# A change to a kernel

A Trainium2 kernel in Tile for eight cores. Each change is traced through the code before it is run; then its result is given, and at the end why.

## The kernel

This version passes the check below.

~~~python
import concourse.bass as bass
import concourse.tile as tile
from concourse import mybir
from concourse.masks import make_identity
BF = mybir.dt.bfloat16
F32 = mybir.dt.float32
U32 = mybir.dt.uint32
ALU = mybir.AluOpType
AF = mybir.ActivationFunctionType
D = 192
I = 384
NS = 16
R = 48
T = 64
TOK = 128
HID = 512
E = 8
EPS = 1e-5
def input_shard_spec():
    return {"x": (("core_a", "core_b", "hbm"), None, None, None)}
def _windows(src2d, rows):
    return [src2d[0:rows, 0:128], src2d[0:rows, 64:192]]
def kernel(tc, ins, outs):
    nc = tc.nc
    x = ins["x"]
    proj_w, proj_b, pos = ins["L0_tok_proj_w"], ins["L0_tok_proj_b"], ins["L0_tok_pos_emb"]
    in_proj_w, conv_w, conv_b = ins["L0_attn_in_proj_w"], ins["L0_attn_conv_w"], ins["L0_attn_conv_b"]
    x_proj_w, dt_proj_w, dt_proj_b = ins["L0_attn_x_proj_w"], ins["L0_attn_dt_proj_w"], ins["L0_attn_dt_proj_b"]
    A_log, Dp, out_proj_w = ins["L0_attn_A_log"], ins["L0_attn_D"], ins["L0_attn_out_proj_w"]
    alpha, fg = ins["L0_attn_alpha"], ins["L0_attn_feature_gating"]
    gate_w = ins["L0_ffn_gate_w"]
    w1, w2, w3 = ins["L0_ffn_w1"], ins["L0_ffn_w2"], ins["L0_ffn_w3"]
    ws1, ws2, ws3 = ins["L0_ffn_ws1"], ins["L0_ffn_ws2"], ins["L0_ffn_ws3"]
    out = outs[0]
    with (
        tc.sbuf_pool(name="const", bufs=1) as cp,
        tc.sbuf_pool(name="work", bufs=1) as wp,
        tc.sbuf_pool(name="rot", bufs=3) as rp,
        tc.psum_pool(name="psA", bufs=3) as pbig,
        tc.psum_pool(name="psB", bufs=2) as pgen,
    ):
        def big(name):
            return pbig.tile([128, 2, 512], F32, name=name, tag="big")
        def gen(name, shape, dt=F32):
            return pgen.tile(shape, dt, name=name, tag="gen")
        xs = wp.tile([64, 8, 8, 16], BF, name="xs")
        nc.sync.dma_start(out=xs[:].rearrange("r p w q -> r (p w q)"), in_=x[:, :, :, :].rearrange("b c h w -> (b c h w)").rearrange("(r f) -> r f", f=1024))
        projT = cp.tile([128, 4, D], BF, name="projT")
        nc.sync.dma_start_transpose(out=projT[:], in_=proj_w[:, :])
        inT = cp.tile([128, 2, 2 * I], BF, name="inT")
        for j, win in enumerate(_windows(in_proj_w, 2 * I)):
            nc.sync.dma_start_transpose(out=inT[:, j:j + 1, :], in_=win)
        posb = cp.tile([65, D], BF, name="posb")
        nc.gpsimd.dma_start(out=posb[0:64, :], in_=pos[0])
        nc.gpsimd.dma_start(out=posb[64:65, :], in_=proj_b[None, :])
        def chan(src, name, extra=None):
            shape = [128, 3] + ([extra] if extra else [])
            t = cp.tile(shape, BF, name=name)
            if extra:
                nc.scalar.dma_start(out=t[:], in_=src.rearrange("(c p) k -> p c k", p=128))
            else:
                nc.gpsimd.dma_start(out=t[:], in_=src.rearrange("(c p) -> p c", p=128))
            return t
        cw_s = chan(conv_w[:, 0, :], "cw_s", 4)
        alog_s = chan(A_log[:, :], "alog_s", NS)
        dtw_s = chan(dt_proj_w[:, :], "dtw_s", R)
        xpn = cp.tile([R, I], BF, name="xpn")
        nc.scalar.dma_start(out=xpn[:], in_=x_proj_w[0:R, :])
        cb_s = chan(conv_b[:], "cb_s")
        dtb_s = chan(dt_proj_b[:], "dtb_s")
        al_s = chan(alpha[:], "al_s")
        d_s = chan(Dp[:], "d_s")
        fg_s = chan(fg[:], "fg_s")
        gw_s = cp.tile([E, D], BF, name="gw_s")
        nc.gpsimd.dma_start(out=gw_s[:], in_=gate_w[:, :])
        xpT = cp.tile([128, 3, R + 2 * NS], BF, name="xpT")
        nc.sync.dma_start_transpose(out=xpT[:], in_=x_proj_w[:, :])
        outT = cp.tile([128, 3, D], BF, name="outT")
        nc.sync.dma_start_transpose(out=outT[:], in_=out_proj_w[:, :])
        def load_pair(a_t, srcs):
            for j in range(2):
                nc.sync.dma_start_transpose(out=a_t[:, j:j + 1, :], in_=srcs[j])
        w1T, w3T, w2T = [], [], []
        sT1 = cp.tile([128, 2, HID], BF, name="sT1")
        load_pair(sT1, _windows(ws1, HID))
        sT3 = cp.tile([128, 2, HID], BF, name="sT3")
        load_pair(sT3, _windows(ws3, HID))
        sT2 = cp.tile([128, 4, D], BF, name="sT2")
        nc.sync.dma_start_transpose(out=sT2[:], in_=ws2[:, :])
        G = 2
        w1f = w1.rearrange("e h d -> (e h) d")
        w3f = w3.rearrange("e h d -> (e h) d")
        w2f = w2.rearrange("e d h -> (e d) h")
        for g in range(E // G):
            t1 = cp.tile([128, 2, G * HID], BF, name=f"t1_{g}")
            t3 = cp.tile([128, 2, G * HID], BF, name=f"t3_{g}")
            t2 = cp.tile([128, 4, G * D], BF, name=f"t2_{g}")
            load_pair(t1, _windows(w1f[g * G * HID:(g + 1) * G * HID], G * HID))
            load_pair(t3, _windows(w3f[g * G * HID:(g + 1) * G * HID], G * HID))
            nc.sync.dma_start_transpose(out=t2[:], in_=w2f[g * G * D:(g + 1) * G * D])
            for i in range(G):
                w1T.append(t1[:, :, i * HID:(i + 1) * HID])
                w3T.append(t3[:, :, i * HID:(i + 1) * HID])
                w2T.append(t2[:, :, i * D:(i + 1) * D])
        w1T.append(sT1[:]); w3T.append(sT3[:]); w2T.append(sT2[:])
        ident = cp.tile([128, 128], BF, name="ident")
        make_identity(nc, ident[:])
        sel = cp.tile([65, 128], BF, name="sel")
        nc.vector.memset(sel[:], 1.0)
        nc.vector.tensor_copy(out=sel[0:64, 0:64], in_=ident[0:64, 0:64])
        nc.vector.tensor_copy(out=sel[0:64, 64:128], in_=ident[0:64, 0:64])
        csel = cp.tile([NS, NS, 128], BF, name="csel")
        nc.vector.tensor_copy(out=csel[:], in_=ident[0:NS, 0:NS].unsqueeze(2).to_broadcast([NS, NS, 128]))
        iota_i = cp.tile([128, E], mybir.dt.int32, name="iota_i")
        nc.gpsimd.iota(iota_i[:], pattern=[[1, E]], base=0, channel_multiplier=0)
        iota_f = cp.tile([128, E], F32, name="iota_f")
        nc.gpsimd.tensor_copy(out=iota_f[:], in_=iota_i[:])
        xpad = [wp.tile([128, 3, 2, T + 3], BF, name="hidpad")]
        hidpad = xpad[0]
        nc.vector.memset(hidpad[:, :, :, 0:3], 0.0)
        dA_t = []
        for i in range(3):
            t = wp.tile([128, 2 * 8, T], F32, name=f"dA{i}")
            nc.gpsimd.memset(t[:, :, 0:1], 0.0)
            dA_t.append(t)
        Aex = cp.tile([128, 3, NS], F32, name="Aex")
        nc.scalar.activation(out=Aex[:], in_=alog_s[:], func=AF.Exp)
        Adiag = cp.tile([128, 3, NS, 128], BF, name="Adiag")
        for c in range(3):
            for n in range(NS):
                eng = nc.vector if c == 0 else nc.gpsimd
                eng.tensor_scalar(out=Adiag[:, c, n, :], in0=ident[:], scalar1=Aex[:, c, n:n + 1], scalar2=None, op0=ALU.mult)
        cw_f = cp.tile([128, 3, 4], F32, name="cw_f")
        nc.vector.tensor_copy(out=cw_f[:], in_=cw_s[:])
        d_f = cp.tile([128, 3], F32, name="d_f")
        nc.vector.tensor_copy(out=d_f[:], in_=d_s[:])
        Cwd = cp.tile([128, 3, 4, 128], BF, name="Cwd")
        Dd = cp.tile([128, 3, 128], BF, name="Dd")
        for c in range(3):
            for k in range(4):
                nc.vector.tensor_scalar(out=Cwd[:, c, k, :], in0=ident[:], scalar1=cw_f[:, c, k:k + 1], scalar2=None, op0=ALU.mult)
            nc.vector.tensor_scalar(out=Dd[:, c, :], in0=ident[:], scalar1=d_f[:, c:c + 1], scalar2=None, op0=ALU.mult)
        mhalf = cp.tile([128, 1], F32, name="mhalf")
        nc.vector.memset(mhalf[:], -0.5)
        xr = wp.tile([64, 8, 8, 16], BF, name="xr")
        nc.vector.tensor_copy(out=xr[:, 0:4].rearrange("r w p q -> r p w q"), in_=xs[:, :, 0:4, :])
        nc.scalar.copy(out=xr[:, 4:8].rearrange("r w p q -> r p w q"), in_=xs[:, :, 4:8, :])
        PTp = gen("PTp", [128, 8, 64], BF)
        for w in range(8):
            nc.tensor.transpose(PTp[:, w, :], xr[:, w].rearrange("r p q -> r (p q)"), ident[0:64, 0:64])
        PT = wp.tile([128, 4, 128], BF, name="PT")
        for j in range(2):
            for h in range(2):
                o = PT[:, 2 * j + h, :].rearrange("f (g w) -> f g w", w=4)
                i_ = PTp[:, j::2, h::2].rearrange("f w g -> f g w")
                if j:
                    nc.scalar.copy(out=o, in_=i_)
                else:
                    nc.vector.tensor_copy(out=o, in_=i_)
        h0p = gen("h0p", [128, D])
        nc.tensor.matmul(h0p[:], lhsT=sel[:], rhs=posb[:], start=True, stop=False)
        for k in range(4):
            nc.tensor.matmul(h0p[:], lhsT=PT[:, k, :], rhs=projT[:, k, :], start=False, stop=(k == 3))
        h0 = wp.tile([128, D], F32, name="h0")
        nc.scalar.copy(out=h0[:], in_=h0p[:])
        def layernorm(src, dst, nm):
            st = wp.tile([128, 6], F32, name="st" + nm)
            nc.vector.bn_stats(out=st[:], in_=src)
            mv = wp.tile([128, 2], F32, name="mv" + nm)
            nc.vector.bn_aggr(out=mv[:], in_=st[:])
            rs = wp.tile([128, 1], F32, name="rs" + nm)
            ve = wp.tile([128, 1], F32, name="ve" + nm)
            nc.vector.tensor_scalar(out=ve[:], in0=mv[:, 1:2], scalar1=EPS, scalar2=None, op0=ALU.add)
            nc.gpsimd.tensor_tensor(out=rs[:], in0=ve[:], in1=mhalf[:], op=ALU.pow)
            nc.vector.tensor_scalar(out=dst, in0=src, scalar1=mv[:, 0:1], scalar2=rs[:], op0=ALU.subtract, op1=ALU.mult)
        def transpose_x(xn, nm):
            p = gen("xTp" + nm, [128, 2, 128], BF)
            nc.tensor.transpose(p[:, 0, :], xn[:, 0:128], ident[:])
            nc.tensor.transpose(p[:, 1, :], xn[:, 64:192], ident[:])
            s = wp.tile([128, 2, 128], BF, name="xT" + nm)
            nc.vector.memset(s[0:64, 1, :], 0.0)
            nc.vector.tensor_copy(out=s[:, 0, :], in_=p[:, 0, :])
            nc.vector.tensor_copy(out=s[64:128, 1, :], in_=p[64:128, 1, :])
            return s
        xn = wp.tile([128, D], BF, name="xn")
        layernorm(h0p[:], xn[:], "1")
        xT = transpose_x(xn, "1")
        hidp = gen("hidp", [128, 3, 128])
        for c in range(3):
            nc.tensor.matmul(hidp[:, c, :], lhsT=inT[:, 0, c * 128:(c + 1) * 128], rhs=xT[:, 0, :], start=True, stop=False)
            nc.tensor.matmul(hidp[:, c, :], lhsT=inT[:, 1, c * 128:(c + 1) * 128], rhs=xT[:, 1, :], start=False, stop=True)
        for c in range(3):
            o = hidpad[:, c, :, 3:3 + T]
            i_ = hidp[:, c, :].rearrange("p (b t) -> p b t", b=2)
            if c == 1:
                nc.vector.tensor_copy(out=o, in_=i_)
            else:
                nc.scalar.copy(out=o, in_=i_)
        convp = gen("convp", [128, 3, 2, T])
        hB = wp.tile([128, 3, 128], BF, name="hB")
        for c in range(3):
            for k in range(4):
                nc.tensor.matmul(convp[:, c, :, :], lhsT=Cwd[:, c, k, :], rhs=hidpad[:, c, :, k:k + T], start=(k == 0), stop=(k == 3))
        for c in range(3):
            nc.scalar.activation(out=hB[:, c, :], in_=convp[:, c].rearrange("p b t -> p (b t)"), func=AF.Silu, bias=cb_s[:, c:c + 1])
        gatep = gen("gatep", [128, 3, 128])
        for c in range(3):
            cc = 3 + c
            nc.tensor.matmul(gatep[:, c, :], lhsT=inT[:, 0, cc * 128:(cc + 1) * 128], rhs=xT[:, 0, :], start=True, stop=False)
            nc.tensor.matmul(gatep[:, c, :], lhsT=inT[:, 1, cc * 128:(cc + 1) * 128], rhs=xT[:, 1, :], start=False, stop=True)
        sg = wp.tile([128, 3, 2, T], BF, name="sg")
        nc.scalar.activation(out=sg[:].rearrange("p c b t -> p c (b t)"), in_=gatep[:], func=AF.Silu)
        nc.gpsimd.tensor_tensor(out=sg[:, :, :, T - 1], in0=sg[:, :, :, T - 1], in1=fg_s[:].unsqueeze(2).to_broadcast([128, 3, 2]), op=ALU.mult)
        dwp = gen("dwp", [R, 3, 128], BF)
        for c in range(3):
            nc.tensor.transpose(dwp[:, c, :], dtw_s[:, c, :], ident[:])
        dwT = cp.tile([R, I], BF, name="dwT")
        nc.scalar.copy(out=dwT[:], in_=dwp[:].rearrange("r c i -> r (c i)"))
        Mdt = cp.tile([128, 3, I], BF, name="Mdt")
        for c in range(3):
            mp = gen("mp", [128, I])
            nc.tensor.matmul(mp[:], lhsT=xpn[:, c * 128:(c + 1) * 128], rhs=dwT[:], start=True, stop=True)
            nc.scalar.copy(out=Mdt[:, c, :], in_=mp[:])
        gwp = gen("gwp", [128, 2, E], BF)
        nc.tensor.transpose(gwp[:, 0, :], gw_s[:, 0:128], ident[0:E, 0:E])
        nc.tensor.transpose(gwp[:, 1, :], gw_s[:, 64:192], ident[0:E, 0:E])
        gwT = cp.tile([128, 2, E], BF, name="gwT")
        nc.scalar.copy(out=gwT[:], in_=gwp[:])
        dtp = gen("dtp", [128, 3, 128])
        for c in range(3):
            for k in range(3):
                nc.tensor.matmul(dtp[:, c, :], lhsT=Mdt[:, k, c * 128:(c + 1) * 128], rhs=hB[:, k, :], start=(k == 0), stop=(k == 2))
        dt = wp.tile([128, 3, 2, T], BF, name="dt")
        for c in range(3):
            nc.scalar.activation(out=dt[:, c].rearrange("p b t -> p (b t)"), in_=dtp[:, c, :], func=AF.Softplus, bias=dtb_s[:, c:c + 1])
        nc.vector.tensor_tensor(out=dt[:, :, :, T - 1], in0=dt[:, :, :, T - 1], in1=al_s[:].unsqueeze(2).to_broadcast([128, 3, 2]), op=ALU.mult)
        u = wp.tile([128, 3, 128], BF, name="u")
        nc.vector.tensor_tensor(out=u[:], in0=dt[:].rearrange("p c b t -> p c (b t)"), in1=hB[:], op=ALU.mult)
        bp = gen("bp", [128, NS])
        for k in range(3):
            nc.tensor.matmul(bp[:], lhsT=hB[:, k, :], rhs=xpT[:, k, R:R + NS], start=(k == 0), stop=(k == 2))
        b_s = wp.tile([128, NS], F32, name="b_s")
        nc.vector.tensor_copy(out=b_s[:], in_=bp[:])
        Bd = wp.tile([128, NS, 128], BF, name="Bd")
        for n in range(NS):
            nc.vector.tensor_scalar(out=Bd[:, n, :], in0=ident[:], scalar1=b_s[:, n:n + 1], scalar2=None, op0=ALU.mult)
        up = gen("up", [128, 3, 128], BF)
        for c in range(3):
            nc.tensor.transpose(up[:, c, :], u[:, c, :], ident[:])
        uT = wp.tile([128, 3, 128], BF, name="uT")
        nc.vector.tensor_copy(out=uT[:], in_=up[:])
        cpp = gen("cpp", [NS, 128])
        for k in range(3):
            nc.tensor.matmul(cpp[:], lhsT=xpT[:, k, R + NS:R + 2 * NS], rhs=hB[:, k, :], start=(k == 0), stop=(k == 2))
        c_s = wp.tile([NS, 128], BF, name="c_s")
        nc.scalar.copy(out=c_s[:], in_=cpp[:])
        Cb = wp.tile([128, NS, 128], BF, name="Cb")
        def emit_C(h):
            t = big("Cp")
            for n in range(8):
                nc.tensor.matmul(t[:, n // 4, (n % 4) * 128:(n % 4 + 1) * 128], lhsT=csel[:, h * 8 + n, :], rhs=c_s[:], start=True, stop=True)
            nc.scalar.copy(out=Cb[:, h * 8:(h + 1) * 8, :].rearrange("p n t -> p (n t)"), in_=t[:].rearrange("p a b -> p (a b)"))
        yB = wp.tile([128, 3, 128], BF, name="yB")
        for c in range(3):
            yp = gen("yp", [128, 128])
            nc.tensor.matmul(yp[:], lhsT=Dd[:, c, :], rhs=hB[:, c, :], start=True, stop=False)
            for h in range(2):
                zt = big("zt")
                for n in range(8):
                    nc.tensor.matmul(zt[:, n // 4, (n % 4) * 128:(n % 4 + 1) * 128], lhsT=Adiag[:, c, h * 8 + n, :],
                                     rhs=dt[:, c].rearrange("p b t -> p (b t)"), start=True, stop=True)
                dA = dA_t[(c * 2 + h) % 3]
                nc.scalar.activation(out=dA[:, :, 1:T], in_=zt[:].rearrange("p a (m t) -> p (a m) t", t=T)[:, :, 1:T], func=AF.Exp, scale=-1.0)
                db = big("db")
                for a in range(2):
                    nc.tensor.matmul(db[:, a, :], lhsT=uT[:, c, :], rhs=Bd[:, h * 8 + a * 4:h * 8 + a * 4 + 4, :].rearrange("p n t -> p (n t)"), start=True, stop=True)
                S = rp.tile([128, 8 * 128], BF, name="S")
                nc.vector.tensor_tensor_scan(out=S[:], data0=dA[:].rearrange("p m t -> p (m t)"), data1=db[:].rearrange("p a b -> p (a b)"),
                                             initial=0.0, op0=ALU.mult, op1=ALU.add)
                if c == 0:
                    emit_C(h)
                pr = rp.tile([128, 8, 128], BF, name="pr")
                eng = nc.gpsimd if (c * 2 + h) in (0, 2) else nc.vector
                eng.tensor_tensor(out=pr[:], in0=S[:].rearrange("p (n t) -> p n t", t=128), in1=Cb[:, h * 8:(h + 1) * 8, :], op=ALU.mult)
                for n in range(8):
                    nc.tensor.matmul(yp[:], lhsT=ident[:], rhs=pr[:, n, :], start=False, stop=(h == 1 and n == 7))
            nc.vector.tensor_tensor(out=yB[:, c, :], in0=yp[:], in1=sg[:, c].rearrange("p b t -> p (b t)"), op=ALU.mult)
        op_ = gen("op_", [128, D])
        for c in range(3):
            nc.tensor.matmul(op_[:], lhsT=yB[:, c, :], rhs=outT[:, c, :], start=(c == 0), stop=(c == 2))
        h2 = wp.tile([128, D], F32, name="h2")
        nc.vector.tensor_tensor(out=h2[:], in0=op_[:], in1=h0[:], op=ALU.add)
        xn2 = wp.tile([128, D], BF, name="xn2")
        layernorm(h2[:], xn2[:], "2")
        x2T = transpose_x(xn2, "2")
        lgp = gen("lgp", [128, E])
        nc.tensor.matmul(lgp[:], lhsT=x2T[:, 0, :], rhs=gwT[:, 0, :], start=True, stop=False)
        nc.tensor.matmul(lgp[:], lhsT=x2T[:, 1, :], rhs=gwT[:, 1, :], start=False, stop=True)
        lg = wp.tile([128, E], F32, name="lg")
        nc.vector.tensor_copy(out=lg[:], in_=lgp[:])
        m8 = wp.tile([128, 8], F32, name="m8")
        nc.vector.max(out=m8[:], in_=lg[:])
        ix = wp.tile([128, 8], U32, name="ix")
        nc.vector.max_index(out=ix[:], in_max=m8[:], in_values=lg[:])
        ixf = wp.tile([128, 2], F32, name="ixf")
        nc.vector.tensor_copy(out=ixf[:], in_=ix[:, 0:2])
        ms = wp.tile([128, 8], F32, name="ms")
        nc.vector.tensor_scalar(out=ms[:], in0=m8[:], scalar1=m8[:, 0:1], scalar2=None, op0=ALU.subtract)
        e8 = wp.tile([128, 8], F32, name="e8")
        zs = wp.tile([128, 1], F32, name="zs")
        nc.scalar.activation(out=e8[:], in_=ms[:], func=AF.Exp, accum_out=zs[:])
        s2 = wp.tile([128, 1], F32, name="s2")
        nc.vector.tensor_tensor(out=s2[:], in0=e8[:, 0:1], in1=e8[:, 1:2], op=ALU.add)
        den = wp.tile([128, 1], F32, name="den")
        nc.vector.scalar_tensor_tensor(out=den[:], in0=zs[:], scalar=1e-20, in1=s2[:], op0=ALU.mult, op1=ALU.add)
        rec = wp.tile([128, 1], F32, name="rec")
        nc.vector.reciprocal(out=rec[:], in_=den[:])
        wt = wp.tile([128, 2], F32, name="wt")
        nc.vector.tensor_scalar(out=wt[:], in0=e8[:, 0:2], scalar1=rec[:], scalar2=None, op0=ALU.mult)
        q0 = wp.tile([128, E], F32, name="q0")
        nc.vector.tensor_scalar(out=q0[:], in0=iota_f[:], scalar1=ixf[:, 0:1], scalar2=wt[:, 0:1], op0=ALU.is_equal, op1=ALU.mult)
        q1 = wp.tile([128, E], F32, name="q1")
        nc.vector.tensor_scalar(out=q1[:], in0=iota_f[:], scalar1=ixf[:, 1:2], scalar2=wt[:, 1:2], op0=ALU.is_equal, op1=ALU.mult)
        cwt = wp.tile([128, E], F32, name="cwt")
        nc.vector.tensor_tensor(out=cwt[:], in0=q0[:], in1=q1[:], op=ALU.add)
        acc = wp.tile([128, D], F32, name="acc")
        mine = wp.tile([128, D], BF, name="mine")
        order = [8] + list(range(8))
        prev = h2
        for oi, e in enumerate(order):
            ab = big("ab")
            for m in range(4):
                ms_ = slice(m * 128, (m + 1) * 128)
                nc.tensor.matmul(ab[:, 0, ms_], lhsT=w1T[e][:, 0, ms_], rhs=x2T[:, 0, :], start=True, stop=False)
                nc.tensor.matmul(ab[:, 0, ms_], lhsT=w1T[e][:, 1, ms_], rhs=x2T[:, 1, :], start=False, stop=True)
            for m in range(4):
                ms_ = slice(m * 128, (m + 1) * 128)
                nc.tensor.matmul(ab[:, 1, ms_], lhsT=w3T[e][:, 0, ms_], rhs=x2T[:, 0, :], start=True, stop=False)
                nc.tensor.matmul(ab[:, 1, ms_], lhsT=w3T[e][:, 1, ms_], rhs=x2T[:, 1, :], start=False, stop=True)
            sl = rp.tile([128, HID], BF, name="sl")
            nc.scalar.activation(out=sl[:], in_=ab[:, 0, :], func=AF.Silu)
            hh = rp.tile([128, HID], BF, name="hh")
            nc.vector.tensor_tensor(out=hh[:], in0=ab[:, 1, :], in1=sl[:], op=ALU.mult)
            yp2 = gen("yp2", [128, D])
            for m in range(4):
                nc.tensor.matmul(yp2[:], lhsT=hh[:, m * 128:(m + 1) * 128], rhs=w2T[e][:, m, :], start=(m == 0), stop=(m == 3))
            dst = mine if oi == 8 else acc
            if e == 8:
                nc.vector.tensor_tensor(out=dst[:], in0=yp2[:], in1=prev[:], op=ALU.add)
            else:
                nc.vector.scalar_tensor_tensor(out=dst[:], in0=yp2[:], scalar=cwt[:, e:e + 1], in1=prev[:], op0=ALU.mult, op1=ALU.add)
            prev = dst
        every = wp.tile([128, 8, D], BF, name="every")
        with tc.collective(replica_groups=[list(range(8))], shared_outs=[every[:]], sems=1) as cc:
            (recv,) = cc.sems
            inc = cc.remote_dma_broadcast_einops(every[:], mine[:], remote_sem=recv, repeat="R p f -> S p R f")
            cc.wait_inc(recv, inc, acquire=[every[:]])
        of = out.rearrange("b n d -> (b n) d").rearrange("(r p) d -> p r d", p=128)
        nc.sync.dma_start(out=of, in_=every[:])
~~~

## The check

Each version is built for the chip and then run in the instruction-level simulator with its race detector on. The run must end, and the outputs must be finite and agree with the reference within bounds. A version can fail by a data race, a semaphore race, a deadlock, NaN or inf, wrong values, a read of memory that it has not written, or a refusal by the build. The simulator fills memory that was never written with NaN and refuses most reads of bytes that still belong to an earlier tile. Tile gives a tile its slot at its first write; tiles of one tag take their slots in the order in which the code first writes them, while other ready work may be reordered; a deadlock over slots is found when the kernel is built.

## Change 1, to the kernel above

~~~diff
--- before.py
+++ after.py
@@ -45,36 +45,38 @@
             return pgen.tile(shape, dt, name=name, tag="gen")
         xs = wp.tile([64, 8, 8, 16], BF, name="xs")
         nc.sync.dma_start(out=xs[:].rearrange("r p w q -> r (p w q)"), in_=x[:, :, :, :].rearrange("b c h w -> (b c h w)").rearrange("(r f) -> r f", f=1024))
+        alog_s = cp.tile([128, 3, NS], BF, name="alog_s")
+        nc.scalar.dma_start(out=alog_s[:], in_=A_log.rearrange("(c p) k -> p c k", p=128))
+        cw_s = cp.tile([128, 3, 4], BF, name="cw_s")
+        nc.scalar.dma_start(out=cw_s[:], in_=conv_w[:, 0, :].rearrange("(c p) k -> p c k", p=128))
+        nc.scalar.preload_act_table_set("natural_log_exp_and_others")
+        ident = cp.tile([128, 128], BF, name="ident")
+        make_identity(nc, ident[:])
+        posb = cp.tile([65, D], BF, name="posb")
+        nc.gpsimd.dma_start(out=posb[0:64, :], in_=pos[0])
+        nc.gpsimd.dma_start(out=posb[64:65, :], in_=proj_b[None, :])
         projT = cp.tile([128, 4, D], BF, name="projT")
         nc.sync.dma_start_transpose(out=projT[:], in_=proj_w[:, :])
         inT = cp.tile([128, 2, 2 * I], BF, name="inT")
         for j, win in enumerate(_windows(in_proj_w, 2 * I)):
             nc.sync.dma_start_transpose(out=inT[:, j:j + 1, :], in_=win)
-        posb = cp.tile([65, D], BF, name="posb")
-        nc.gpsimd.dma_start(out=posb[0:64, :], in_=pos[0])
-        nc.gpsimd.dma_start(out=posb[64:65, :], in_=proj_b[None, :])
-        def chan(src, name, extra=None):
-            shape = [128, 3] + ([extra] if extra else [])
-            t = cp.tile(shape, BF, name=name)
-            if extra:
-                nc.scalar.dma_start(out=t[:], in_=src.rearrange("(c p) k -> p c k", p=128))
-            else:
-                nc.gpsimd.dma_start(out=t[:], in_=src.rearrange("(c p) -> p c", p=128))
+        def chan(eng, src, name):
+            t = cp.tile([128, 3], BF, name=name)
+            eng.dma_start(out=t[:], in_=src.rearrange("(c p) -> p c", p=128))
             return t
-        cw_s = chan(conv_w[:, 0, :], "cw_s", 4)
-        alog_s = chan(A_log[:, :], "alog_s", NS)
-        dtw_s = chan(dt_proj_w[:, :], "dtw_s", R)
+        cb_s = chan(nc.gpsimd, conv_b[:], "cb_s")
+        dtb_s = chan(nc.gpsimd, dt_proj_b[:], "dtb_s")
+        dtw_s = cp.tile([128, 3, R], BF, name="dtw_s")
+        nc.sync.dma_start(out=dtw_s[:], in_=dt_proj_w.rearrange("(c p) k -> p c k", p=128))
         xpn = cp.tile([R, I], BF, name="xpn")
-        nc.scalar.dma_start(out=xpn[:], in_=x_proj_w[0:R, :])
-        cb_s = chan(conv_b[:], "cb_s")
-        dtb_s = chan(dt_proj_b[:], "dtb_s")
-        al_s = chan(alpha[:], "al_s")
-        d_s = chan(Dp[:], "d_s")
-        fg_s = chan(fg[:], "fg_s")
-        gw_s = cp.tile([E, D], BF, name="gw_s")
-        nc.gpsimd.dma_start(out=gw_s[:], in_=gate_w[:, :])
+        nc.sync.dma_start(out=xpn[:], in_=x_proj_w[0:R, :])
         xpT = cp.tile([128, 3, R + 2 * NS], BF, name="xpT")
         nc.sync.dma_start_transpose(out=xpT[:], in_=x_proj_w[:, :])
+        al_s = chan(nc.sync, alpha[:], "al_s")
+        d_s = chan(nc.sync, Dp[:], "d_s")
+        fg_s = chan(nc.sync, fg[:], "fg_s")
+        gw_s = cp.tile([E, D], BF, name="gw_s")
+        nc.sync.dma_start(out=gw_s[:], in_=gate_w[:, :])
         outT = cp.tile([128, 3, D], BF, name="outT")
         nc.sync.dma_start_transpose(out=outT[:], in_=out_proj_w[:, :])
         def load_pair(a_t, srcs):
@@ -87,10 +89,10 @@
         load_pair(sT3, _windows(ws3, HID))
         sT2 = cp.tile([128, 4, D], BF, name="sT2")
         nc.sync.dma_start_transpose(out=sT2[:], in_=ws2[:, :])
-        G = 2
         w1f = w1.rearrange("e h d -> (e h) d")
         w3f = w3.rearrange("e h d -> (e h) d")
         w2f = w2.rearrange("e d h -> (e d) h")
+        G = 4
         for g in range(E // G):
             t1 = cp.tile([128, 2, G * HID], BF, name=f"t1_{g}")
             t3 = cp.tile([128, 2, G * HID], BF, name=f"t3_{g}")
@@ -103,199 +105,247 @@
                 w3T.append(t3[:, :, i * HID:(i + 1) * HID])
                 w2T.append(t2[:, :, i * D:(i + 1) * D])
         w1T.append(sT1[:]); w3T.append(sT3[:]); w2T.append(sT2[:])
-        ident = cp.tile([128, 128], BF, name="ident")
-        make_identity(nc, ident[:])
+        def diag(out, vals, m):
+            nc.gpsimd.affine_select(out=out, in_=vals.unsqueeze(2).to_broadcast([128, m, 128]), compare_op=ALU.is_equal, fill=0.0, base=0,
+                                    pattern=[[0, m], [-1, 128]], channel_multiplier=1)
+        eps_t = cp.tile([128, 1], F32, name="eps_t")
+        nc.vector.memset(eps_t[:], EPS)
+        one_t = cp.tile([128, 1], F32, name="one_t")
+        nc.vector.memset(one_t[:], 1.0)
         sel = cp.tile([65, 128], BF, name="sel")
         nc.vector.memset(sel[:], 1.0)
-        nc.vector.tensor_copy(out=sel[0:64, 0:64], in_=ident[0:64, 0:64])
-        nc.vector.tensor_copy(out=sel[0:64, 64:128], in_=ident[0:64, 0:64])
-        csel = cp.tile([NS, NS, 128], BF, name="csel")
-        nc.vector.tensor_copy(out=csel[:], in_=ident[0:NS, 0:NS].unsqueeze(2).to_broadcast([NS, NS, 128]))
-        iota_i = cp.tile([128, E], mybir.dt.int32, name="iota_i")
-        nc.gpsimd.iota(iota_i[:], pattern=[[1, E]], base=0, channel_multiplier=0)
-        iota_f = cp.tile([128, E], F32, name="iota_f")
-        nc.gpsimd.tensor_copy(out=iota_f[:], in_=iota_i[:])
-        xpad = [wp.tile([128, 3, 2, T + 3], BF, name="hidpad")]
-        hidpad = xpad[0]
+        hidpad = wp.tile([128, 3, 2, T + 3], BF, name="hidpad")
         nc.vector.memset(hidpad[:, :, :, 0:3], 0.0)
+        c_s = wp.tile([128, 128], BF, name="c_s")
+        nc.vector.memset(c_s[:], 0.0)
+        xTs = []
+        for nm in "12":
+            t = wp.tile([128, 2, 128], BF, name="xT" + nm)
+            nc.vector.memset(t[0:64, 1, :], 0.0)
+            xTs.append(t)
         dA_t = []
         for i in range(3):
             t = wp.tile([128, 2 * 8, T], F32, name=f"dA{i}")
-            nc.gpsimd.memset(t[:, :, 0:1], 0.0)
+            nc.vector.memset(t[:, :, 0:1], 0.0)
             dA_t.append(t)
-        Aex = cp.tile([128, 3, NS], F32, name="Aex")
-        nc.scalar.activation(out=Aex[:], in_=alog_s[:], func=AF.Exp)
-        Adiag = cp.tile([128, 3, NS, 128], BF, name="Adiag")
-        for c in range(3):
-            for n in range(NS):
-                eng = nc.vector if c == 0 else nc.gpsimd
-                eng.tensor_scalar(out=Adiag[:, c, n, :], in0=ident[:], scalar1=Aex[:, c, n:n + 1], scalar2=None, op0=ALU.mult)
-        cw_f = cp.tile([128, 3, 4], F32, name="cw_f")
-        nc.vector.tensor_copy(out=cw_f[:], in_=cw_s[:])
-        d_f = cp.tile([128, 3], F32, name="d_f")
-        nc.vector.tensor_copy(out=d_f[:], in_=d_s[:])
-        Cwd = cp.tile([128, 3, 4, 128], BF, name="Cwd")
-        Dd = cp.tile([128, 3, 128], BF, name="Dd")
-        for c in range(3):
-            for k in range(4):
-                nc.vector.tensor_scalar(out=Cwd[:, c, k, :], in0=ident[:], scalar1=cw_f[:, c, k:k + 1], scalar2=None, op0=ALU.mult)
-            nc.vector.tensor_scalar(out=Dd[:, c, :], in0=ident[:], scalar1=d_f[:, c:c + 1], scalar2=None, op0=ALU.mult)
-        mhalf = cp.tile([128, 1], F32, name="mhalf")
-        nc.vector.memset(mhalf[:], -0.5)
+        nc.vector.tensor_copy(out=sel[0:64, :].rearrange("p (a t) -> p a t", a=2), in_=ident[0:64, 0:64].unsqueeze(1).to_broadcast([64, 2, 64]))
         xr = wp.tile([64, 8, 8, 16], BF, name="xr")
         nc.vector.tensor_copy(out=xr[:, 0:4].rearrange("r w p q -> r p w q"), in_=xs[:, :, 0:4, :])
         nc.scalar.copy(out=xr[:, 4:8].rearrange("r w p q -> r p w q"), in_=xs[:, :, 4:8, :])
+        Aex = cp.tile([128, 3, NS], BF, name="Aex")
+        nc.scalar.activation(out=Aex[:], in_=alog_s[:], func=AF.Exp)
+        Cwd = cp.tile([128, 12, 128], BF, name="Cwd")
+        diag(Cwd[:], cw_s[:].rearrange("p c k -> p (c k)"), 12)
+        Adiag = cp.tile([128, 3, NS, 128], BF, name="Adiag")
+        for c in range(3):
+            diag(Adiag[:, c], Aex[:, c, :], NS)
         PTp = gen("PTp", [128, 8, 64], BF)
         for w in range(8):
             nc.tensor.transpose(PTp[:, w, :], xr[:, w].rearrange("r p q -> r (p q)"), ident[0:64, 0:64])
         PT = wp.tile([128, 4, 128], BF, name="PT")
         for j in range(2):
-            for h in range(2):
-                o = PT[:, 2 * j + h, :].rearrange("f (g w) -> f g w", w=4)
-                i_ = PTp[:, j::2, h::2].rearrange("f w g -> f g w")
-                if j:
-                    nc.scalar.copy(out=o, in_=i_)
-                else:
-                    nc.vector.tensor_copy(out=o, in_=i_)
+            o = PT[:, 2 * j:2 * j + 2, :].rearrange("f h (g w) -> f h g w", w=4)
+            i_ = PTp[:, j::2, :].rearrange("f w (g h) -> f h g w", h=2)
+            if j:
+                nc.scalar.copy(out=o, in_=i_)
+            else:
+                nc.vector.tensor_copy(out=o, in_=i_)
+        def embed(p, stop):
+            nc.tensor.matmul(p[:], lhsT=sel[:], rhs=posb[:], start=True, stop=False)
+            for k in range(4):
+                nc.tensor.matmul(p[:], lhsT=PT[:, k, :], rhs=projT[:, k, :], start=False, stop=(stop and k == 3))
         h0p = gen("h0p", [128, D])
-        nc.tensor.matmul(h0p[:], lhsT=sel[:], rhs=posb[:], start=True, stop=False)
-        for k in range(4):
-            nc.tensor.matmul(h0p[:], lhsT=PT[:, k, :], rhs=projT[:, k, :], start=False, stop=(k == 3))
-        h0 = wp.tile([128, D], F32, name="h0")
-        nc.scalar.copy(out=h0[:], in_=h0p[:])
+        embed(h0p, True)
         def layernorm(src, dst, nm):
             st = wp.tile([128, 6], F32, name="st" + nm)
             nc.vector.bn_stats(out=st[:], in_=src)
             mv = wp.tile([128, 2], F32, name="mv" + nm)
             nc.vector.bn_aggr(out=mv[:], in_=st[:])
+            lv = wp.tile([128, 1], F32, name="lv" + nm)
+            nc.scalar.activation(out=lv[:], in_=mv[:, 1:2], func=AF.Ln, bias=eps_t[:])
             rs = wp.tile([128, 1], F32, name="rs" + nm)
-            ve = wp.tile([128, 1], F32, name="ve" + nm)
-            nc.vector.tensor_scalar(out=ve[:], in0=mv[:, 1:2], scalar1=EPS, scalar2=None, op0=ALU.add)
-            nc.gpsimd.tensor_tensor(out=rs[:], in0=ve[:], in1=mhalf[:], op=ALU.pow)
+            nc.scalar.activation(out=rs[:], in_=lv[:], func=AF.Exp, scale=-0.5)
             nc.vector.tensor_scalar(out=dst, in0=src, scalar1=mv[:, 0:1], scalar2=rs[:], op0=ALU.subtract, op1=ALU.mult)
-        def transpose_x(xn, nm):
-            p = gen("xTp" + nm, [128, 2, 128], BF)
+        def transpose_x(xn, i):
+            p = gen(f"xTp{i}", [128, 2, 128], BF)
             nc.tensor.transpose(p[:, 0, :], xn[:, 0:128], ident[:])
             nc.tensor.transpose(p[:, 1, :], xn[:, 64:192], ident[:])
-            s = wp.tile([128, 2, 128], BF, name="xT" + nm)
-            nc.vector.memset(s[0:64, 1, :], 0.0)
+            s = xTs[i]
             nc.vector.tensor_copy(out=s[:, 0, :], in_=p[:, 0, :])
-            nc.vector.tensor_copy(out=s[64:128, 1, :], in_=p[64:128, 1, :])
+            nc.scalar.copy(out=s[64:128, 1, :], in_=p[64:128, 1, :])
             return s
         xn = wp.tile([128, D], BF, name="xn")
         layernorm(h0p[:], xn[:], "1")
-        xT = transpose_x(xn, "1")
+        nc.scalar.preload_act_table_set("silu_and_others")
+        xT = transpose_x(xn, 0)
         hidp = gen("hidp", [128, 3, 128])
         for c in range(3):
-            nc.tensor.matmul(hidp[:, c, :], lhsT=inT[:, 0, c * 128:(c + 1) * 128], rhs=xT[:, 0, :], start=True, stop=False)
-            nc.tensor.matmul(hidp[:, c, :], lhsT=inT[:, 1, c * 128:(c + 1) * 128], rhs=xT[:, 1, :], start=False, stop=True)
+            for j in range(2):
+                nc.tensor.matmul(hidp[:, c, :], lhsT=inT[:, j, c * 128:(c + 1) * 128], rhs=xT[:, j, :], start=(j == 0), stop=(j == 1))
         for c in range(3):
             o = hidpad[:, c, :, 3:3 + T]
             i_ = hidp[:, c, :].rearrange("p (b t) -> p b t", b=2)
             if c == 1:
+                nc.scalar.copy(out=o, in_=i_)
+            else:
                 nc.vector.tensor_copy(out=o, in_=i_)
-            else:
-                nc.scalar.copy(out=o, in_=i_)
-        convp = gen("convp", [128, 3, 2, T])
-        hB = wp.tile([128, 3, 128], BF, name="hB")
-        for c in range(3):
-            for k in range(4):
-                nc.tensor.matmul(convp[:, c, :, :], lhsT=Cwd[:, c, k, :], rhs=hidpad[:, c, :, k:k + T], start=(k == 0), stop=(k == 3))
-        for c in range(3):
-            nc.scalar.activation(out=hB[:, c, :], in_=convp[:, c].rearrange("p b t -> p (b t)"), func=AF.Silu, bias=cb_s[:, c:c + 1])
         gatep = gen("gatep", [128, 3, 128])
         for c in range(3):
             cc = 3 + c
-            nc.tensor.matmul(gatep[:, c, :], lhsT=inT[:, 0, cc * 128:(cc + 1) * 128], rhs=xT[:, 0, :], start=True, stop=False)
-            nc.tensor.matmul(gatep[:, c, :], lhsT=inT[:, 1, cc * 128:(cc + 1) * 128], rhs=xT[:, 1, :], start=False, stop=True)
+            for j in range(2):
+                nc.tensor.matmul(gatep[:, c, :], lhsT=inT[:, j, cc * 128:(cc + 1) * 128], rhs=xT[:, j, :], start=(j == 0), stop=(j == 1))
         sg = wp.tile([128, 3, 2, T], BF, name="sg")
         nc.scalar.activation(out=sg[:].rearrange("p c b t -> p c (b t)"), in_=gatep[:], func=AF.Silu)
-        nc.gpsimd.tensor_tensor(out=sg[:, :, :, T - 1], in0=sg[:, :, :, T - 1], in1=fg_s[:].unsqueeze(2).to_broadcast([128, 3, 2]), op=ALU.mult)
+        convp = big("convp")[:, 0, 0:384].rearrange("p (c b t) -> p c b t", c=3, b=2)
+        hB = wp.tile([128, 3, 128], BF, name="hB")
+        for c in range(3):
+            for k in range(4):
+                nc.tensor.matmul(convp[:, c, :, :], lhsT=Cwd[:, c * 4 + k, :], rhs=hidpad[:, c, :, k:k + T], start=(k == 0), stop=(k == 3))
+        for c in range(3):
+            nc.scalar.activation(out=hB[:, c, :], in_=convp[:, c].rearrange("p b t -> p (b t)"), func=AF.Silu, bias=cb_s[:, c:c + 1])
+        nc.scalar.preload_act_table_set("natural_log_exp_and_others")
+        dtb_f = cp.tile([128, 3], F32, name="dtb_f")
+        nc.vector.tensor_copy(out=dtb_f[:], in_=dtb_s[:])
         dwp = gen("dwp", [R, 3, 128], BF)
         for c in range(3):
             nc.tensor.transpose(dwp[:, c, :], dtw_s[:, c, :], ident[:])
         dwT = cp.tile([R, I], BF, name="dwT")
-        nc.scalar.copy(out=dwT[:], in_=dwp[:].rearrange("r c i -> r (c i)"))
+        nc.vector.tensor_copy(out=dwT[:], in_=dwp[:].rearrange("r c i -> r (c i)"))
         Mdt = cp.tile([128, 3, I], BF, name="Mdt")
         for c in range(3):
             mp = gen("mp", [128, I])
             nc.tensor.matmul(mp[:], lhsT=xpn[:, c * 128:(c + 1) * 128], rhs=dwT[:], start=True, stop=True)
-            nc.scalar.copy(out=Mdt[:, c, :], in_=mp[:])
+            if c == 1:
+                nc.scalar.copy(out=Mdt[:, c, :], in_=mp[:])
+            else:
+                nc.vector.tensor_copy(out=Mdt[:, c, :], in_=mp[:])
+        dtp = big("dtp")[:, 0, 0:384].rearrange("p (c t) -> p c t", c=3)
+        for c in range(3):
+            for k in range(3):
+                nc.tensor.matmul(dtp[:, c, :], lhsT=Mdt[:, k, c * 128:(c + 1) * 128], rhs=hB[:, k, :], start=(k == 0), stop=(k == 2))
+        bp = gen("bp", [128, NS])
+        for k in range(3):
+            nc.tensor.matmul(bp[:], lhsT=hB[:, k, :], rhs=xpT[:, k, R:R + NS], start=(k == 0), stop=(k == 2))
+        cpp = gen("cpp", [R + 2 * NS, 128])
+        for k in range(3):
+            nc.tensor.matmul(cpp[:], lhsT=xpT[:, k, :], rhs=hB[:, k, :], start=(k == 0), stop=(k == 2))
+        dt = wp.tile([128, 3, 2, T], BF, name="dt")
+        u = wp.tile([128, 3, 128], BF, name="u")
+        vm = wp.tile([128, 3, 128], F32, name="vm")
+        ev = wp.tile([128, 3, 128], F32, name="ev")
+        b_s = wp.tile([128, NS], F32, name="b_s")
+        for c in range(3):
+            nc.vector.tensor_scalar(out=vm[:, c, :], in0=dtp[:, c, :], scalar1=dtb_f[:, c:c + 1], scalar2=20.0, op0=ALU.add, op1=ALU.min)
+        nc.vector.tensor_copy(out=b_s[:], in_=bp[:])
+        for c in range(3):
+            nc.scalar.activation(out=ev[:, c, :], in_=vm[:, c, :], func=AF.Exp)
+            nc.scalar.activation(out=ev[:, c, :], in_=ev[:, c, :], func=AF.Ln, bias=one_t[:])
+            nc.vector.scalar_tensor_tensor(out=dt[:, c].rearrange("p b t -> p (b t)"), in0=dtp[:, c, :], scalar=dtb_f[:, c:c + 1], in1=ev[:, c, :], op0=ALU.add, op1=ALU.max)
+            nc.vector.tensor_tensor(out=dt[:, c, :, T - 1], in0=dt[:, c, :, T - 1], in1=al_s[:, c:c + 1].to_broadcast([128, 2]), op=ALU.mult)
+            nc.vector.tensor_tensor(out=u[:, c, :], in0=dt[:, c].rearrange("p b t -> p (b t)"), in1=hB[:, c, :], op=ALU.mult)
+        nc.scalar.copy(out=c_s[64:80, :], in_=cpp[64:80, :])
+        Bd = wp.tile([128, NS, 128], BF, name="Bd")
+        diag(Bd[:, 0:8], b_s[:, 0:8], 8)
+        diag(Bd[:, 8:16], b_s[:, 8:16], 8)
+        Dd = cp.tile([128, 3, 128], BF, name="Dd")
+        diag(Dd[:], d_s[:], 3)
+        csel = cp.tile([128, NS, 128], BF, name="csel")
+        nc.vector.tensor_copy(out=csel[:], in_=ident[:, 64:64 + NS].unsqueeze(2).to_broadcast([128, NS, 128]))
+        nc.gpsimd.tensor_tensor(out=sg[:, :, :, T - 1], in0=sg[:, :, :, T - 1], in1=fg_s[:].unsqueeze(2).to_broadcast([128, 3, 2]), op=ALU.mult)
+        up = gen("up", [128, 3, 128], BF)
+        uT = wp.tile([128, 3, 128], BF, name="uT")
+        for c in range(3):
+            nc.tensor.transpose(up[:, c, :], u[:, c, :], ident[:])
+            nc.vector.tensor_copy(out=uT[:, c, :], in_=up[:, c, :])
+        iota_i = cp.tile([128, E], mybir.dt.int32, name="iota_i")
+        nc.gpsimd.iota(iota_i[:], pattern=[[1, E]], base=0, channel_multiplier=0)
+        iota_f = cp.tile([128, E], F32, name="iota_f")
+        nc.gpsimd.tensor_copy(out=iota_f[:], in_=iota_i[:])
+        Cb = wp.tile([128, NS, 128], BF, name="Cb")
+        def emit_C(q):
+            t = gen("Cp", [128, 4, 128])
+            for n in range(4):
+                nc.tensor.matmul(t[:, n, :], lhsT=csel[:, q * 4 + n, :], rhs=c_s[:], start=True, stop=True)
+            nc.scalar.copy(out=Cb[:, q * 4:(q + 1) * 4, :], in_=t[:])
+        yB = wp.tile([128, 3, 128], BF, name="yB")
+        units = [(c, h) for c in range(3) for h in range(2)]
+        dbs, Ss, prs, yps = {}, {}, {}, {}
+        def prep(i):
+            c, h = units[i]
+            zt = big("zt")
+            for n in range(8):
+                nc.tensor.matmul(zt[:, n // 4, (n % 4) * 128:(n % 4 + 1) * 128], lhsT=Adiag[:, c, h * 8 + n, :],
+                                 rhs=dt[:, c].rearrange("p b t -> p (b t)"), start=True, stop=True)
+            dA = dA_t[i % 3]
+            z4 = zt[:].rearrange("p a (m t) -> p (a m) t", t=T)
+            for a in range(2 if i == 0 else 1):
+                m = slice(a * 8, a * 8 + 8) if i == 0 else slice(0, 16)
+                nc.scalar.activation(out=dA[:, m, 1:T], in_=z4[:, m, 1:T], func=AF.Exp, scale=-1.0)
+            db = big("db")
+            for a in range(2):
+                nc.tensor.matmul(db[:, a, :], lhsT=uT[:, c, :], rhs=Bd[:, h * 8 + a * 4:h * 8 + a * 4 + 4, :].rearrange("p n t -> p (n t)"), start=True, stop=True)
+            dbs[i] = (dA, db)
+        def scan(i):
+            dA, db = dbs[i]
+            S = rp.tile([128, 8, 128], BF, name="S")
+            pr = rp.tile([128, 8, 128], BF, name="pr")
+            c, h = units[i]
+            parts = 2 if i in (0, 5) else 1
+            w = 16 // parts
+            for a in range(parts):
+                nc.vector.tensor_tensor_scan(out=S[:].rearrange("p n (b t) -> p (n b t)", b=2)[:, a * w * T:(a + 1) * w * T], data0=dA[:, a * w:(a + 1) * w, :].rearrange("p m t -> p (m t)"),
+                                             data1=db[:].rearrange("p a b -> p (a b)")[:, a * w * T:(a + 1) * w * T],
+                                             initial=0.0, op0=ALU.mult, op1=ALU.add)
+                if i == 5:
+                    nc.vector.tensor_tensor(out=pr[:, a * 4:a * 4 + 4, :], in0=S[:, a * 4:a * 4 + 4, :], in1=Cb[:, h * 8 + a * 4:h * 8 + a * 4 + 4, :], op=ALU.mult)
+            prs[i] = (S, pr)
+        def prod(i):
+            S, pr = prs[i]
+            h = units[i][1]
+            nc.gpsimd.tensor_tensor(out=pr[:], in0=S[:], in1=Cb[:, h * 8:(h + 1) * 8, :], op=ALU.mult)
+        def ysum(i):
+            c, h = units[i]
+            if h == 0:
+                yps[c] = gen("yp", [128, 128])
+                nc.tensor.matmul(yps[c][:], lhsT=Dd[:, c, :], rhs=hB[:, c, :], start=True, stop=False)
+            for n in range(8):
+                nc.tensor.matmul(yps[c][:], lhsT=ident[:], rhs=prs[i][1][:, n, :], start=False, stop=(h == 1 and n == 7))
+            if h == 1:
+                nc.vector.tensor_tensor(out=yB[:, c, :], in0=yps[c][:], in1=sg[:, c].rearrange("p b t -> p (b t)"), op=ALU.mult)
+        prep(0)
+        scan(0)
+        emit_C(0); emit_C(1)
+        prod(0)
+        prep(1)
+        scan(1)
+        emit_C(2); emit_C(3)
+        prod(1)
         gwp = gen("gwp", [128, 2, E], BF)
         nc.tensor.transpose(gwp[:, 0, :], gw_s[:, 0:128], ident[0:E, 0:E])
         nc.tensor.transpose(gwp[:, 1, :], gw_s[:, 64:192], ident[0:E, 0:E])
         gwT = cp.tile([128, 2, E], BF, name="gwT")
         nc.scalar.copy(out=gwT[:], in_=gwp[:])
-        dtp = gen("dtp", [128, 3, 128])
-        for c in range(3):
-            for k in range(3):
-                nc.tensor.matmul(dtp[:, c, :], lhsT=Mdt[:, k, c * 128:(c + 1) * 128], rhs=hB[:, k, :], start=(k == 0), stop=(k == 2))
-        dt = wp.tile([128, 3, 2, T], BF, name="dt")
-        for c in range(3):
-            nc.scalar.activation(out=dt[:, c].rearrange("p b t -> p (b t)"), in_=dtp[:, c, :], func=AF.Softplus, bias=dtb_s[:, c:c + 1])
-        nc.vector.tensor_tensor(out=dt[:, :, :, T - 1], in0=dt[:, :, :, T - 1], in1=al_s[:].unsqueeze(2).to_broadcast([128, 3, 2]), op=ALU.mult)
-        u = wp.tile([128, 3, 128], BF, name="u")
-        nc.vector.tensor_tensor(out=u[:], in0=dt[:].rearrange("p c b t -> p c (b t)"), in1=hB[:], op=ALU.mult)
-        bp = gen("bp", [128, NS])
-        for k in range(3):
-            nc.tensor.matmul(bp[:], lhsT=hB[:, k, :], rhs=xpT[:, k, R:R + NS], start=(k == 0), stop=(k == 2))
-        b_s = wp.tile([128, NS], F32, name="b_s")
-        nc.vector.tensor_copy(out=b_s[:], in_=bp[:])
-        Bd = wp.tile([128, NS, 128], BF, name="Bd")
-        for n in range(NS):
-            nc.vector.tensor_scalar(out=Bd[:, n, :], in0=ident[:], scalar1=b_s[:, n:n + 1], scalar2=None, op0=ALU.mult)
-        up = gen("up", [128, 3, 128], BF)
-        for c in range(3):
-            nc.tensor.transpose(up[:, c, :], u[:, c, :], ident[:])
-        uT = wp.tile([128, 3, 128], BF, name="uT")
-        nc.vector.tensor_copy(out=uT[:], in_=up[:])
-        cpp = gen("cpp", [NS, 128])
-        for k in range(3):
-            nc.tensor.matmul(cpp[:], lhsT=xpT[:, k, R + NS:R + 2 * NS], rhs=hB[:, k, :], start=(k == 0), stop=(k == 2))
-        c_s = wp.tile([NS, 128], BF, name="c_s")
-        nc.scalar.copy(out=c_s[:], in_=cpp[:])
-        Cb = wp.tile([128, NS, 128], BF, name="Cb")
-        def emit_C(h):
-            t = big("Cp")
-            for n in range(8):
-                nc.tensor.matmul(t[:, n // 4, (n % 4) * 128:(n % 4 + 1) * 128], lhsT=csel[:, h * 8 + n, :], rhs=c_s[:], start=True, stop=True)
-            nc.scalar.copy(out=Cb[:, h * 8:(h + 1) * 8, :].rearrange("p n t -> p (n t)"), in_=t[:].rearrange("p a b -> p (a b)"))
-        yB = wp.tile([128, 3, 128], BF, name="yB")
-        for c in range(3):
-            yp = gen("yp", [128, 128])
-            nc.tensor.matmul(yp[:], lhsT=Dd[:, c, :], rhs=hB[:, c, :], start=True, stop=False)
-            for h in range(2):
-                zt = big("zt")
-                for n in range(8):
-                    nc.tensor.matmul(zt[:, n // 4, (n % 4) * 128:(n % 4 + 1) * 128], lhsT=Adiag[:, c, h * 8 + n, :],
-                                     rhs=dt[:, c].rearrange("p b t -> p (b t)"), start=True, stop=True)
-                dA = dA_t[(c * 2 + h) % 3]
-                nc.scalar.activation(out=dA[:, :, 1:T], in_=zt[:].rearrange("p a (m t) -> p (a m) t", t=T)[:, :, 1:T], func=AF.Exp, scale=-1.0)
-                db = big("db")
-                for a in range(2):
-                    nc.tensor.matmul(db[:, a, :], lhsT=uT[:, c, :], rhs=Bd[:, h * 8 + a * 4:h * 8 + a * 4 + 4, :].rearrange("p n t -> p (n t)"), start=True, stop=True)
-                S = rp.tile([128, 8 * 128], BF, name="S")
-                nc.vector.tensor_tensor_scan(out=S[:], data0=dA[:].rearrange("p m t -> p (m t)"), data1=db[:].rearrange("p a b -> p (a b)"),
-                                             initial=0.0, op0=ALU.mult, op1=ALU.add)
-                if c == 0:
-                    emit_C(h)
-                pr = rp.tile([128, 8, 128], BF, name="pr")
-                eng = nc.gpsimd if (c * 2 + h) in (0, 2) else nc.vector
-                eng.tensor_tensor(out=pr[:], in0=S[:].rearrange("p (n t) -> p n t", t=128), in1=Cb[:, h * 8:(h + 1) * 8, :], op=ALU.mult)
-                for n in range(8):
-                    nc.tensor.matmul(yp[:], lhsT=ident[:], rhs=pr[:, n, :], start=False, stop=(h == 1 and n == 7))
-            nc.vector.tensor_tensor(out=yB[:, c, :], in0=yp[:], in1=sg[:, c].rearrange("p b t -> p (b t)"), op=ALU.mult)
+        for i in range(2, 6):
+            prep(i)
+            ysum(i - 2)
+            scan(i)
+            if i < 5:
+                prod(i)
+        ysum(4)
         op_ = gen("op_", [128, D])
-        for c in range(3):
-            nc.tensor.matmul(op_[:], lhsT=yB[:, c, :], rhs=outT[:, c, :], start=(c == 0), stop=(c == 2))
+        embed(op_, False)
+        for c in range(2):
+            nc.tensor.matmul(op_[:], lhsT=yB[:, c, :], rhs=outT[:, c, :], start=False, stop=False)
+        ysum(5)
+        nc.tensor.matmul(op_[:], lhsT=yB[:, 2, :], rhs=outT[:, 2, :], start=False, stop=True)
+        xn2 = wp.tile([128, D], BF, name="xn2")
+        layernorm(op_[:], xn2[:], "2")
         h2 = wp.tile([128, D], F32, name="h2")
-        nc.vector.tensor_tensor(out=h2[:], in0=op_[:], in1=h0[:], op=ALU.add)
-        xn2 = wp.tile([128, D], BF, name="xn2")
-        layernorm(h2[:], xn2[:], "2")
-        x2T = transpose_x(xn2, "2")
+        nc.scalar.copy(out=h2[:], in_=op_[:])
+        x2T = transpose_x(xn2, 1)
         lgp = gen("lgp", [128, E])
-        nc.tensor.matmul(lgp[:], lhsT=x2T[:, 0, :], rhs=gwT[:, 0, :], start=True, stop=False)
-        nc.tensor.matmul(lgp[:], lhsT=x2T[:, 1, :], rhs=gwT[:, 1, :], start=False, stop=True)
+        for j in range(2):
+            nc.tensor.matmul(lgp[:], lhsT=x2T[:, j, :], rhs=gwT[:, j, :], start=(j == 0), stop=(j == 1))
         lg = wp.tile([128, E], F32, name="lg")
         nc.vector.tensor_copy(out=lg[:], in_=lgp[:])
         m8 = wp.tile([128, 8], F32, name="m8")
@@ -323,33 +373,44 @@
         nc.vector.tensor_scalar(out=q1[:], in0=iota_f[:], scalar1=ixf[:, 1:2], scalar2=wt[:, 1:2], op0=ALU.is_equal, op1=ALU.mult)
         cwt = wp.tile([128, E], F32, name="cwt")
         nc.vector.tensor_tensor(out=cwt[:], in0=q0[:], in1=q1[:], op=ALU.add)
+        nc.scalar.preload_act_table_set("silu_and_others")
         acc = wp.tile([128, D], F32, name="acc")
         mine = wp.tile([128, D], BF, name="mine")
         order = [8] + list(range(8))
-        prev = h2
-        for oi, e in enumerate(order):
+        abs_ = {}
+        def up_proj(e):
             ab = big("ab")
-            for m in range(4):
-                ms_ = slice(m * 128, (m + 1) * 128)
-                nc.tensor.matmul(ab[:, 0, ms_], lhsT=w1T[e][:, 0, ms_], rhs=x2T[:, 0, :], start=True, stop=False)
-                nc.tensor.matmul(ab[:, 0, ms_], lhsT=w1T[e][:, 1, ms_], rhs=x2T[:, 1, :], start=False, stop=True)
-            for m in range(4):
-                ms_ = slice(m * 128, (m + 1) * 128)
-                nc.tensor.matmul(ab[:, 1, ms_], lhsT=w3T[e][:, 0, ms_], rhs=x2T[:, 0, :], start=True, stop=False)
-                nc.tensor.matmul(ab[:, 1, ms_], lhsT=w3T[e][:, 1, ms_], rhs=x2T[:, 1, :], start=False, stop=True)
+            for a, wT in ((0, w1T[e]), (1, w3T[e])):
+                for m in range(4):
+                    ms_ = slice(m * 128, (m + 1) * 128)
+                    for j in range(2):
+                        nc.tensor.matmul(ab[:, a, ms_], lhsT=wT[:, j, ms_], rhs=x2T[:, j, :], start=(j == 0), stop=(j == 1))
             sl = rp.tile([128, HID], BF, name="sl")
-            nc.scalar.activation(out=sl[:], in_=ab[:, 0, :], func=AF.Silu)
             hh = rp.tile([128, HID], BF, name="hh")
-            nc.vector.tensor_tensor(out=hh[:], in0=ab[:, 1, :], in1=sl[:], op=ALU.mult)
+            parts = 2 if e == 7 else 1
+            w = HID // parts
+            for q in range(parts):
+                qs = slice(q * w, (q + 1) * w)
+                nc.scalar.activation(out=sl[:, qs], in_=ab[:, 0, qs], func=AF.Silu)
+                nc.vector.tensor_tensor(out=hh[:, qs], in0=ab[:, 1, qs], in1=sl[:, qs], op=ALU.mult)
+            abs_[e] = hh
+        def down_proj(e, prev):
+            hh = abs_[e]
             yp2 = gen("yp2", [128, D])
             for m in range(4):
                 nc.tensor.matmul(yp2[:], lhsT=hh[:, m * 128:(m + 1) * 128], rhs=w2T[e][:, m, :], start=(m == 0), stop=(m == 3))
-            dst = mine if oi == 8 else acc
+            dst = mine if e == 7 else acc
             if e == 8:
                 nc.vector.tensor_tensor(out=dst[:], in0=yp2[:], in1=prev[:], op=ALU.add)
             else:
                 nc.vector.scalar_tensor_tensor(out=dst[:], in0=yp2[:], scalar=cwt[:, e:e + 1], in1=prev[:], op0=ALU.mult, op1=ALU.add)
-            prev = dst
+            return dst
+        prev = h2
+        up_proj(order[0])
+        for oi in range(9):
+            if oi + 1 < 9:
+                up_proj(order[oi + 1])
+            prev = down_proj(order[oi], prev)
         every = wp.tile([128, 8, D], BF, name="every")
         with tc.collective(replica_groups=[list(range(8))], shared_outs=[every[:]], sems=1) as cc:
             (recv,) = cc.sems
~~~

### Trace

1. The diff, hunk by hunk.
 - Loads: `alog_s` and `cw_s` come first on the scalar queue; `ident` and `posb` move up; `dtw_s`, `xpn`, `al_s`, `d_s`, `fg_s`, `gw_s` move to sync; `chan` takes an engine.
 - Experts: `G = 4`, so `t1`/`t3` are [128, 2, 2048] and `t2` is [128, 4, 768].
 - Constants: `diag` uses `affine_select`; new `eps_t`, `one_t`, `xTs`, a 128-row `c_s` and a 128-row `csel`.
 - Front: `embed` helper; layernorm by Ln and Exp; `convp` and `dtp` move to tag "big".
 - Softplus becomes min, Exp, Ln, max; `cpp` grows to 80 rows.
 - Scan: `prep`/`scan`/`prod`/`ysum` pipeline; `Cp` moves to "gen"; `op_` also accumulates the embedding.
 - MoE: `up_proj` runs one expert ahead of `down_proj`.

2. Does each moved load precede its reader? `alog_s` precedes `Aex`, `cw_s` precedes `diag(Cwd...)`, `d_s` precedes `diag(Dd...)`, and `dtb_s` precedes the `dtb_f` copy. The [128, 3] loads on sync are plain copies with no cast, which the Trainium skill assigns to either DMA path. All transposes remain on the sync queue, so no second transposing stream appears.

3. G = 4: g runs 0 and 1. For g = 0 the rows are 0:2048 of `w1f` and 0:768 of `w2f`; for g = 1 they are 2048:4096 and 768:1536. Expert i takes `t1[:, :, i*512:(i+1)*512]`, so list indices 0..7 and then 8 (shared) match the old order. Expert bytes are unchanged in total.

4. `diag`: the affine value is p - t with pattern `[[0, m], [-1, 128]]` and multiplier 1. Equality keeps the value, otherwise fill 0.0. For p = 5 only column 5 keeps vals[5, m]. Shapes: `Cwd` m = 12 from "(c k)", read as `c * 4 + k`; `Adiag` m = 16 per c; `Bd` in halves of 8; `Dd` m = 3. All operands are SBUF: `b_s` is copied out of `bp` first, so GpSimd touches no PSUM. `Aex` in bf16 is rounded where `Adiag` was rounded before; the product with one is the same.

5. `PT`: PTp element 2g+h was read as `h::2`; now "(g h)" with h = 2 gives the same index. Output [f, h, g, w] with g = 32, w = 4 fills columns 4g+w of slot 2j+h, and j::2 gives four windows. Same mapping. `sel[0:64, :]` as two copies of the 64x64 identity matches the old pair, with row 64 still ones from the memset.

6. Is any part of `c_s` or `csel` unwritten? `c_s` is fully memset to 0; rows 64:80 come from `cpp[64:80]`, where R + NS = 64, exactly the C rows of `xpT`. `csel[k, n, :]` is ident[k, 64+n], one only at k = 64+n. The 128-row contraction picks row 64+n and multiplies other rows, all zero, by zero. The copy starts at partition 64 on both sides. Closed.

7. `xTs`: lower half of window 1 is memset, upper half copied by ScalarE from `p[64:128, 1]`. All 128 rows are covered before the matmuls.

8. Softplus: vm = min(x, 20), ev = ln(1 + e^vm), dt = max(x, ev). For x = 0, ev = 0.693; for x = 30, ev is about 20 and max gives 30. Exp cannot overflow at 20. Both scalars `dtb_f` and 20.0 are fp32; `one_t` is memset. Each STT has one PSUM input and one SBUF input. The alpha multiply precedes `u`, as before.

9. Layernorm: exp(-0.5 ln(var + eps)) is rsqrt. `eps_t` keeps the Ln argument positive. `op_` is now embedding plus the three yB products, equal to the old sum; `h2` copies it before xTp1 or lgp needs more than the two slots.

10. PSUM space: "big" takes 3 x 2 = 6 banks, "gen" 2, total 8. `Cp` at 4 x 128 x 4 = 2048 bytes fills one bank.

11. Could two "gen" slots block? First writes: PTp, h0p, xTp0, hidp, gatep, dwp, mp x3, bp, cpp, up, Cp0, Cp1, Cp2, Cp3, gwp, yp0, yp1, yp2, op_, xTp1, lgp. xTp0 needs PTp, released by the PT copies; hidp needs h0p, released by `xn`. up needs bp, released by `b_s`; Cp0 needs cpp, released by `c_s`. yp0 lives from ysum(0) to ysum(1), with no other gen tile demanded between. op_ takes yp1's slot after its yB read; yp2 stays open in the other slot until ysum(5), which needs no new slot. xTp1 then reuses yp2's. No cycle.

12. "big": convp, dtp, zt0, db0, zt1, db1 and so on. db0 needs convp, freed by the hB activations; zt1 needs dtp, freed by the last dt; db1 needs zt0, freed by the dA Exp; zt2 needs db0, freed by scan(0), which is earlier in code. At the end, ab tiles: up_proj frees its own ab through its two reads. No cycle.

13. Rotating tiles, three slots. S3 needs prod(0); S5 needs prod(2). pr is first written in prod(0)..prod(4), then in scan(5). pr3 needs ysum(0), pr4 ysum(1), pr5 ysum(2), which is issued at i = 4. hh for the next expert needs only the down_proj two earlier. Good.

14. Scan halves: for i = 0 and 5, w = 8, each half covers 512 columns. `dA[:, :, 0:1]` is zero at every segment start, including m = 8, so initial 0.0 in the second half loses nothing. Exp writes columns 1:T and leaves column 0 alone. At i = 5, `pr` quarters a*4 to a*4+4 match 512 columns. `Cb` for h = 1 comes from emit_C(2) and (3), before prod(1). dA slot i % 3 is rewritten at i = 3 after scan(0).

15. Do accumulation groups collide? By the Trainium skill, `first_mm` clears written-bits for the whole bank in the quadrants written. yp and op_ hold separate banks while open. Within convp, dtp, hidp and ab, each column group finishes before the next starts, so finished data stay. `up` interleaves transposes with reads in one bank; Tile serialises engines per bank, and nothing accumulates there.

16. Activation tables: the Trainium skill says `natural_log_exp_and_others` holds exp and ln, that copy is in every set, and that the compiler back end loads before each activation needing a set. `silu_and_others` is not named there; the printed lines do not show the builder's list.

17. MoE order is 8, 0..7; `mine` is written at e = 7, the last, before the unchanged broadcast. The halves for e = 7 cover 0:256 and 256:512 of hh.

18. The riskiest new accesses are the open yp2 and op_ groups over two "gen" slots, closed by ysum(5) needing no new tile, and the `c_s[64:80]` window, closed by the full memset. Remaining doubt lies in builder acceptance of the preload names and `affine_select` forms, and in small routing shifts. The forecast is a pass.

Verdict before the run: it passes the check (chance of passing: 80 in 100).

### Result

The version passed the check.

## Why change 1 passed

A near version read memory that it had not written, or went out of bounds:

~~~text
concourse.bass_interp.WorkerFailure: Worker process crashed during simulation: 1 (exit code 1), 2 (exit code 1), 3 (exit code 1), 4 (exit code 1), 5 (exit code 1), 6 (exit code 1), 7 (exit code 1), 8 (exit code 1)
Worker 1 raised RuntimeError: Attempt to read data for sbuf tensor Cb_357 (id: 68) accessed memory that's uninitialized
(The other workers' errors are in this exception's `raised`, and on stderr.)
~~~

From that version to this one:

~~~diff
--- before.py
+++ after.py
@@ -299,7 +299,9 @@
                 if i == 5:
                     nc.vector.tensor_tensor(out=pr[:, a * 4:a * 4 + 4, :], in0=S[:, a * 4:a * 4 + 4, :], in1=Cb[:, h * 8 + a * 4:h * 8 + a * 4 + 4, :], op=ALU.mult)
-            if i != 5:
-                nc.gpsimd.tensor_tensor(out=pr[:], in0=S[:], in1=Cb[:, h * 8:(h + 1) * 8, :], op=ALU.mult)
-            prs[i] = pr
+            prs[i] = (S, pr)
+        def prod(i):
+            S, pr = prs[i]
+            h = units[i][1]
+            nc.gpsimd.tensor_tensor(out=pr[:], in0=S[:], in1=Cb[:, h * 8:(h + 1) * 8, :], op=ALU.mult)
         def ysum(i):
             c, h = units[i]
@@ -308,5 +310,5 @@
                 nc.tensor.matmul(yps[c][:], lhsT=Dd[:, c, :], rhs=hB[:, c, :], start=True, stop=False)
             for n in range(8):
-                nc.tensor.matmul(yps[c][:], lhsT=ident[:], rhs=prs[i][:, n, :], start=False, stop=(h == 1 and n == 7))
+                nc.tensor.matmul(yps[c][:], lhsT=ident[:], rhs=prs[i][1][:, n, :], start=False, stop=(h == 1 and n == 7))
             if h == 1:
                 nc.vector.tensor_tensor(out=yB[:, c, :], in0=yps[c][:], in1=sg[:, c].rearrange("p b t -> p (b t)"), op=ALU.mult)
@@ -314,7 +316,9 @@
         scan(0)
         emit_C(0); emit_C(1)
+        prod(0)
         prep(1)
         scan(1)
         emit_C(2); emit_C(3)
+        prod(1)
         gwp = gen("gwp", [128, 2, E], BF)
         nc.tensor.transpose(gwp[:, 0, :], gw_s[:, 0:128], ident[0:E, 0:E])
@@ -326,4 +330,6 @@
             ysum(i - 2)
             scan(i)
+            if i < 5:
+                prod(i)
         ysum(4)
         op_ = gen("op_", [128, D])
~~~

`Cb` is where this version could most easily have broken: it is a plain tile whose quarters 0 and 1 `emit_C(q)` writes, in code order, only after `scan(0)`, and quarters 2 and 3 only after `scan(1)`. Here `scan` at unit 0 writes only `S` and does not read `Cb`. The read sits in `prod(i)`, called as `prod(0)` after `emit_C(0); emit_C(1)` (entries 0 to 7) and as `prod(1)` after `emit_C(2); emit_C(3)` (entries 8 to 15). Units 2 to 4 run `prod` later still, and unit 5 reads `Cb` inside `scan` with all 16 entries written.

In the near version the product `in1=Cb[:, h * 8:(h + 1) * 8, :]` stood inside `scan` under `if i != 5`, so `scan(0)` read `Cb` before `emit_C(0)`. The message says that `Cb_357` was read uninitialized. It does not name the reading instruction; unit 0's product is the first in code order, and unit 1's had the same order against `emit_C(2)`.

The rule comes from the code and the message: dependencies follow the order in which accesses are traced, so a read traced before its first writer has no write to wait for. In the earlier passing kernel `emit_C(h)` under `if c == 0` stood between the scan and the product. A run on a chip: not run.

The trace in hindsight. The forecast was right. Step 14 came nearest to the deciding point with "`Cb` for h = 1 comes from emit_C(2) and (3), before prod(1)"; it left out the pair that matters first, `emit_C(0); emit_C(1)` before `prod(0)`.

False: step 14, "`pr` quarters": each range of 4 out of 8 entries is a half. Step 13, "the down_proj two earlier", holds only if counted from the current expert: with three slots, the `hh` of `order[k]` waits for the `down_proj` of `order[k-3]`. Step 12, "its two reads": expert 7 has two parts, so four reads of its `ab`. Step 6, "other rows, all zero": the other 15 rows of `c_s[64:80]` hold C values, and only the zeros of `csel` remove them. Step 11's list of first writes stops at `lgp`; the nine `yp2` tiles of `down_proj` follow in the same tag.

Step 16 rested on an unprinted list of table names and step 18 doubted the `affine_select` forms and routing shifts; the result settles these for this check.

To carry over. When a loop body is split into helper functions called by hand, check for each tile filled in pieces that every helper reading a piece is called after the helper that first writes it, starting with the first unit.
